# A change to a kernel

A Trainium2 kernel in Tile for eight cores. Each change is traced through the code before it is run; then its result is given, and at the end why.

## The inputs

From the reference program:

~~~python
kernel_name = 'mk_adj_resnorm_d1_adj_r2_177c25'
_drawn_inputs = setup_float32
def setup_float32(seed: int=0):
    np.random.seed(seed)
    _w = jnp.asarray
    def _rec_inputs():
        import jax
        import jax.numpy as jnp
        _gk = jax.random.key(0)
        x = -0.0002928 + 1 * jax.random.normal(jax.random.fold_in(_gk, 1), (4096, 256), jnp.float32)
        _a = jax.random.bernoulli(jax.random.fold_in(_gk, 2), 0.000976562, (4096, 4096))
        _a = jnp.logical_or(_a, jnp.eye(4096, dtype=bool))
        _af = _a.astype(jnp.float32)
        adj = _af
        return (x, adj)
    x, adj = _rec_inputs()
    def _L0_gnn_setup():
        import jax, jax.numpy as jnp
        import numpy as np
        N = 4096
        F_IN = 256
        F_OUT = 256
        DENSITY = 0.01
        key = jax.random.key(0)
        k_x, k_adj, k_w, k_b = jax.random.split(key, 4)
        input_features = jax.random.normal(k_x, (N, F_IN), dtype=jnp.float32)
        adj = (jax.random.uniform(k_adj, (N, N)) < DENSITY).astype(jnp.float32)
        idx = jnp.arange(N)
        adj = adj.at[idx, idx].set(1.0)
        W = jax.random.normal(k_w, (F_IN, F_OUT), dtype=jnp.float32) / np.sqrt(F_IN)
        b = jax.random.normal(k_b, (F_OUT,), dtype=jnp.float32) * 0.01
        return {'input_features': input_features, 'adj': adj, 'W': W, 'b': b}
    _L0_gnn_all = _L0_gnn_setup()
    _L0_gnn_in = {k: v for k, v in _L0_gnn_all.items() if k in ('W', 'b')}
    del _L0_gnn_all
    return {'x': x, 'adj': adj, 'L0_gnn_W': _L0_gnn_in['W'], 'L0_gnn_b': _L0_gnn_in['b']}
def setup_float32(seed=0):
    import zlib
    import numpy as np
    out = dict(_drawn_inputs(seed))
    spreads = {}
    factors = {'L0_gnn_b': 5.607}
    for name, (base, spread) in spreads.items():
        noise = np.random.default_rng([zlib.crc32(name.encode()), seed]).standard_normal(out[name].shape)
        drawn = base * np.exp(spread * noise) if base else spread * noise
        out[name] = jnp.asarray(drawn.astype(out[name].dtype))
    for name, factor in factors.items():
        out[name] = (out[name] * factor).astype(out[name].dtype)
    return out
def setup_inputs():
    return {k: jnp.asarray(v).astype(jnp.bfloat16) for k, v in setup_float32(0).items()}
~~~

## The kernel

This version passes the check below.

~~~python
import contextlib
import numpy as np
import concourse.bass as bass
from concourse import mybir
from concourse.libnrt import (
    PhysicalAddress,
    get_dma_mask_from_physical,
    logical_to_physical_core_id,
)
BF16 = mybir.dt.bfloat16
F32 = mybir.dt.float32
U32 = mybir.dt.uint32
ALU = mybir.AluOpType
ACTF = mybir.ActivationFunctionType
AX = mybir.AxisListType
ENG = mybir.EngineType
N, F = 4096, 256
ROWS = N // 8
XW = 2 * F + 2
def input_shard_spec():
    return {"adj": (("core_a", "core_b", "hbm"), None)}
def _phys(arm, rank):
    return logical_to_physical_core_id(
        arm.logical - arm.logical % 8 + rank, arm.node_id_4, trn_type="TRN2"
    )
def _target(arm, rank):
    phys = _phys(arm, rank)
    pa = PhysicalAddress.from_phys(phys)
    return dict(
        pid=pa.pnc,
        routing_id=pa.rid,
        dma_engine_mask=get_dma_mask_from_physical(arm.pa.phys, phys),
    )
def _incs(arm, rank):
    return bin(get_dma_mask_from_physical(_phys(arm, rank), arm.pa.phys)).count("1")
def kernel(tc, ins, outs):
    nc = tc.nc
    x, adj = ins["x"], ins["adj"]
    W, b = ins["L0_gnn_W"], ins["L0_gnn_b"]
    out = outs[0]
    cst = np.zeros((128, 128 + 2 + 8), np.float32)
    cst[:, :128] = np.eye(128)
    for i in range(128):
        cst[i, 128 + i % 2] = 1.0
        if i % 16 < 8:
            cst[i, 130 + i % 16] = 1.0
    spr = np.zeros((32, 512), np.float32)
    for c in range(32):
        for tau in range(2):
            for z in range(2):
                spr[c, (2 * tau + z) * 128 + 64 * tau + 2 * c + z] = 1.0
    cst_dram = nc.inline_tensor(cst, name="cst_c")
    spr_dram = nc.inline_tensor(spr, name="spr_c")
    with (
        tc.sbuf_pool(name="sb", bufs=1) as sb,
        tc.sbuf_pool(name="jk", bufs=2) as jk,
        tc.psum_pool(name="ps", bufs=1) as psp,
    ):
        xv = x[:, :].rearrange(
            "(q h s t c e) f -> s h q c t (e f)", h=2, q=4, s=2, t=4, c=32, e=2
        )
        av = adj[:, :].rearrange(
            "(r g a) (q h s w) -> r s h q a g w", r=2, g=8, a=32, h=2, q=4, s=2
        )
        units = [(0, 0, 0), (1, 0, 0), (0, 0, 1), (1, 0, 1), (0, 1, 0), (0, 1, 1), (1, 1, 0), (1, 1, 1)]
        X, B, AT = {}, {}, {}
        for s in range(2):
            for h in range(2):
                X[s, h] = sb.tile([128, 4, XW], BF16, name=f"X{s}{h}")
                AT[s, h] = sb.tile([128, 2, 4, 256], U32, name=f"AT{s}{h}")
        for u in units:
            B[u] = sb.tile([128, 8, 256], BF16, name="B%d%d%d" % u)
        cs = sb.tile([128, cst.shape[1]], F32, name="cs")
        sp = sb.tile([32, 512], F32, name="sp")
        idb = sb.tile([128, 128], BF16, name="idb")
        qsel = sb.tile([128, 4], BF16, name="qsel")
        xres = sb.tile([128, 4, F], BF16, name="xres")
        Wt = sb.tile([128, 2, F], BF16, name="Wt")
        bb = sb.tile([128, F], BF16, name="bb")
        wz = sb.tile([128, 512], BF16, name="wz")
        eps = sb.tile([128, 1], F32, name="eps")
        warm = sb.tile([128, 1], F32, name="warm")
        pd = sb.tile([128, 32], F32, name="pd")
        pdT = sb.tile([128, 32], F32, name="pdT")
        pdr = sb.tile([128, 32], F32, name="pdr")
        pdd = sb.tile([32, 8], F32, name="pdd")
        dsb = sb.tile([128, 16], F32, name="dsb")
        dTs = sb.tile([16, 128], F32, name="dTs")
        drv = sb.tile([16, 128], F32, name="drv")
        rdeg = [sb.tile([128, 2], F32, name=f"rdeg{r}") for r in range(2)]
        pieces = [(0, 0, 2), (1, 0, 1), (1, 1, 2)]
        gath = [
            sb.tile([128, 8, m1 - m0, F], BF16, name=f"gath{i}")
            for i, (r, m0, m1) in enumerate(pieces)
        ]
        yo = [
            sb.tile([128, m1 - m0, F], BF16, name=f"yo{i}") for i, (r, m0, m1) in enumerate(pieces)
        ]
        def load_x(s, h, eng, t0=0, t1=4):
            for q in range(4):
                eng.dma_start(
                    out=X[s, h][32 * q : 32 * q + 32, t0:t1, 1 : 2 * F + 1],
                    in_=xv[s][h][q][:, t0:t1],
                )
        def load_a(u, g0=0, g1=8):
            r, s, h = u
            for q in range(4):
                nc.sync.dma_start(
                    out=B[u][32 * q : 32 * q + 32, g0:g1, :], in_=av[r][s][h][q][:, g0:g1]
                )
        pid = nc.partition_id()
        is0 = pid == 0
        nc.vector.memset(X[0, 0][:, :, 0 : XW : XW - 1], 1.0)
        nc.vector.memset(X[0, 1][:, :, 0 : XW : XW - 1], 1.0)
        nc.vector.memset(wz[:], 0.0)
        nc.vector.memset(eps[:], 1e-5)
        nc.vector.memset(pd[:], 0.0)
        nc.vector.memset(qsel[:], 0.0)
        for q in range(4):
            nc.vector.memset(qsel[32 * q : 32 * q + 32, q : q + 1], 1.0)
        for sh in [(1, 0), (1, 1)]:
            nc.vector.memset(X[sh][:, :, 0 : XW : XW - 1], 1.0)
        nc.scalar.activation(warm[:], eps[:], ACTF.Sqrt, bias=eps[:, 0:1])
        load_a(units[0], 0, 4)
        load_a(units[0], 4, 8)
        load_a(units[1])
        load_a(units[2])
        load_a(units[3])
        load_x(1, 0, nc.sync)
        load_a(units[4])
        load_x(1, 1, nc.sync)
        for u in units[5:]:
            load_a(u)
        nc.sync.dma_start(out=cs[:], in_=cst_dram[:, :])
        nc.sync.dma_start(out=Wt[:], in_=W[:, :].rearrange("(h p) f -> p h f", p=128))
        nc.sync.dma_start(out=bb[:], in_=b[:].partition_broadcast(128))
        nc.sync.dma_start(out=sp[:], in_=spr_dram[:, :])
        xr = x[bass.ds(pid * ROWS, ROWS), :]
        nc.sync.dma_start(out=xres[:], in_=xr.rearrange("(m p) f -> p m f", p=128))
        acc = [psp.tile([128, 512], F32, name=f"acc{m}") for m in range(4)]
        dps = psp.tile([128, 16], F32, name="dps")
        dx = psp.tile([128, 256], F32, name="dx")
        zz = psp.tile([128, 2, F], F32, name="zz")
        tp = psp.tile([128, 4, 2, 128], BF16, name="tp")
        started = set()
        def compare(u, g0=0, g1=8):
            v = B[u][:, g0:g1, :].rearrange("p g w -> p (g w)")
            nc.vector.tensor_scalar(v, v, 0.0, None, op0=ALU.not_equal)
        def transp(u, t0=0, t1=4, g0=0, g1=8):
            r, s, h = u
            src = B[u][:].rearrange("p g w -> p (g w)").bitcast(U32)
            src = src.rearrange("p (g t c) -> p t g c", g=8, t=4)[:, t0:t1, g0:g1]
            dst = AT[s, h][:, r].rearrange("p t (g a) -> p t g a", a=32)[:, t0:t1, g0:g1]
            if t1 - t0 == 1:
                src, dst = src[:, 0], dst[:, 0]
            nc.vector.transpose(dst, src)
        def degact(h):
            v = AT[0, h][:].rearrange("p r t i -> p r (t i)").bitcast(BF16)
            v = v.rearrange("p r (t i z) -> p t z r i", t=4, z=2)
            for t in range(4):
                for z in range(2):
                    junk = jk.tile([128, 2, 256], BF16, name="junk")
                    n = 16 * h + 2 * t + z
                    nc.scalar.activation(
                        junk[:], v[:, t, z], ACTF.Copy, accum_out=pd[:, n : n + 1]
                    )
        def degpe(u):
            r, s, h = u
            for kk in range(2):
                for g in range(8):
                    nc.tensor.matmul(
                        dps[:, 2 * h + kk : 16 : 4],
                        lhsT=B[u][:, g, 128 * kk : 128 * kk + 128],
                        rhs=qsel[:],
                        start=(u == units[4] and kk == 0 and g == 0),
                        stop=(u == units[7] and kk == 1 and g == 7),
                        skip_group_check=True,
                    )
        def mains(u, ms=(0, 1)):
            r, s, h = u
            for t in range(4):
                lv = AT[s, h][:, r, t, :].bitcast(BF16).rearrange("p (m i z) -> p z m i", m=2, z=2)
                for z in range(2):
                    for m in ms:
                        st = (r, m) not in started
                        started.add((r, m))
                        nc.tensor.matmul(
                            acc[2 * r + m][:, z : z + F + 1],
                            lhsT=lv[:, z, m],
                            rhs=X[s, h][:, t, z * (F + 1) : (z + 1) * (F + 1)],
                            start=st,
                            stop=(s == 1 and h == 1 and t == 3 and z == 1),
                            skip_group_check=True,
                        )
        T = {}
        def tile1(nm, shape, dt=F32):
            T[nm] = sb.tile(shape, dt, name=nm)
            return T[nm]
        def evict(m):
            y = tile1(f"ybf{m}", [128, F], BF16)
            nc.scalar.copy(y[:], acc[m][:, 1 : F + 1])
        def rowsum(m):
            nc.vector.reduce_sum(
                tile1(f"rs{m}", [128, 1])[:], acc[m][:, 0 : F + 2 : F + 1], axis=AX.X
            )
        def flip(m):
            for h in range(2):
                nc.tensor.transpose(
                    tp[:, m, h, :], T[f"ybf{m}"][:, 128 * h : 128 * h + 128], idb[:]
                )
            nc.scalar.copy(tile1(f"yT{m}", [128, 2, 128], BF16)[:], tp[:, m])
        def wmul(m):
            for h in range(2):
                nc.tensor.matmul(
                    zz[:, m % 2, :],
                    lhsT=T[f"yT{m}"][:, h, :],
                    rhs=Wt[:, h, :],
                    start=(h == 0),
                    stop=(h == 1),
                    skip_group_check=True,
                )
        def bias(m):
            nc.vector.scalar_tensor_tensor(
                tile1(f"v{m}", [128, F])[:],
                bb[:],
                T[f"rs{m}"][:, 0:1],
                zz[:, m % 2, :],
                op0=ALU.mult,
                op1=ALU.add,
            )
        def resid(m):
            nc.vector.scalar_tensor_tensor(
                tile1(f"u{m}", [128, F])[:],
                T[f"v{m}"][:],
                rdeg[m // 2][:, m % 2 : m % 2 + 1],
                xres[:, m, :],
                op0=ALU.mult,
                op1=ALU.add,
            )
        def stats(m):
            nc.vector.bn_stats(tile1(f"st{m}", [128, 6])[:], T[f"u{m}"][:])
            nc.vector.bn_aggr(tile1(f"mv{m}", [128, 2])[:], T[f"st{m}"][:])
            nc.scalar.activation(
                tile1(f"sd{m}", [128, 1])[:], T[f"mv{m}"][:, 1:2], ACTF.Sqrt, bias=eps[:, 0:1]
            )
        def norm(m, dst):
            rstd = tile1(f"rstd{m}", [128, 1])
            nc.vector.reciprocal(rstd[:], T[f"sd{m}"][:])
            nc.vector.tensor_scalar(
                dst, T[f"u{m}"][:], T[f"mv{m}"][:, 0:1], rstd[:, 0:1], op0=ALU.subtract, op1=ALU.mult
            )
        ctx = contextlib.ExitStack()
        with ctx:
            ctx.enter_context(
                tc.manual_schedule(engines={ENG.PE, ENG.DVE, ENG.Activation, ENG.Pool})
            )
            load_x(0, 0, nc.gpsimd, 0, 2)
            load_x(0, 0, nc.gpsimd, 2, 4)
            load_x(0, 1, nc.gpsimd)
            cc = ctx.enter_context(
                tc.collective(
                    replica_groups=[list(range(8))],
                    shared_outs=[pdr[:], drv[:]] + [t[:] for t in gath],
                    sems=2 + len(pieces),
                )
            )
            def deg0_send():
                nc.vector.transpose(pdT[:], pd[:])
                inc = cc.remote_dma_broadcast_einops(
                    pdr[:], pdT[:], remote_sem=cc.sems[0], rearrange="R (S n) c -> S (R n) c"
                )
                cc.wait_inc(cc.sems[0], inc, acquire=[pdr[:]])
            def deg0_sum():
                nc.tensor.matmul(
                    dx[0:32, 0:8], lhsT=pdr[:], rhs=cs[:, 130:138], start=True, stop=True
                )
                nc.vector.tensor_copy(pdd[:], dx[0:32, 0:8])
            def deg0_spread():
                for n in range(4):
                    nc.tensor.matmul(
                        dx[:, 8:10],
                        lhsT=sp[:, 128 * n : 128 * n + 128],
                        rhs=pdd[:, n:8:4],
                        start=(n == 0),
                        stop=(n == 3),
                        skip_group_check=True,
                    )
                nc.vector.reciprocal(rdeg[0][:], dx[:, 8:10])
            def deg1_flip():
                nc.tensor.transpose(dx[0:16, 16:144], dsb[:], cs[:, 0:128])
                nc.vector.tensor_copy(dTs[:], dx[0:16, 16:144])
                inc = cc.remote_dma_broadcast_einops(
                    drv[:], dTs[:], remote_sem=cc.sems[1], rearrange="R (S n) c -> S (R n) c"
                )
                cc.wait_inc(cc.sems[1], inc, acquire=[drv[:]])
            def deg1_recv():
                nc.tensor.matmul(
                    dx[:, 12:14], lhsT=drv[:], rhs=cs[0:16, 128:130], start=True, stop=True
                )
                nc.vector.reciprocal(rdeg[1][:], dx[:, 12:14])
            def final_send(i):
                for arm in tc.SwitchCoreId([ENG.Pool], n=512):
                    rank = arm.logical % 8
                    if rank == 0:
                        cc.wait_entry_barrier(synchronizes=[gath[i][:]])
                        tot = sum(_incs(arm, o) for o in range(1, 8))
                        cc.wait_inc(cc.sems[2 + i], tot, acquire=[gath[i][:, 1:8]])
                    else:
                        cc.remote_dma(
                            gath[i][:, rank], yo[i][:], remote_sem=cc.sems[2 + i], **_target(arm, 0)
                        )
            ov = out[:, :].rearrange("(b m p) f -> m p b f", b=8, m=4)
            def store_own(i):
                r, m0, m1 = pieces[i]
                for m in range(m0, m1):
                    nc.scalar.dma_start(out=ov[2 * r + m][:, 0], in_=yo[i][:, m - m0], cond=is0)
            def store_rest(i):
                r, m0, m1 = pieces[i]
                for m in range(m0, m1):
                    nc.sync.dma_start(
                        out=ov[2 * r + m][:, 1:8], in_=gath[i][:, 1:8, m - m0], cond=is0
                    )
            U = units
            for _ in range(8):
                nc.tensor.matmul(
                    zz[:].rearrange("p m f -> p (m f)"),
                    lhsT=wz[:, 0:128],
                    rhs=wz[:],
                    start=True,
                    stop=True,
                )
            for g0 in (0, 4):
                compare(U[0], g0, g0 + 4)
                for t in range(4):
                    transp(U[0], t, t + 1, g0, g0 + 4)
                mains(U[0], (g0 // 4,))
            def prep(i):
                compare(U[i])
                transp(U[i], 0, 2)
                transp(U[i], 2, 4)
            for i in range(1, 4):
                prep(i)
                mains(U[i])
                if i % 2 == 1:
                    degact(i // 2)
            for i in range(4, 6):
                prep(i)
                degpe(U[i])
                mains(U[i])
            evict(0)
            evict(1)
            prep(6)
            degpe(U[6])
            mains(U[6], (0,))
            deg0_send()
            prep(7)
            nc.vector.tensor_copy(idb[:], cs[:, 0:128])
            mains(U[6], (1,))
            degpe(U[7])
            nc.vector.tensor_copy(dsb[:], dps[:])
            rowsum(0)
            rowsum(1)
            deg0_sum()
            mains(U[7], (0,))
            deg1_flip()
            flip(0)
            flip(1)
            deg0_spread()
            evict(2)
            mains(U[7], (1,))
            rowsum(2)
            wmul(0)
            wmul(1)
            flip(2)
            deg1_recv()
            evict(3)
            bias(0)
            bias(1)
            flip(3)
            resid(0)
            resid(1)
            rowsum(3)
            wmul(2)
            bias(2)
            stats(0)
            stats(1)
            wmul(3)
            bias(3)
            norm(0, yo[0][:, 0])
            norm(1, yo[0][:, 1])
            final_send(0)
            resid(2)
            resid(3)
            stats(2)
            stats(3)
            norm(2, yo[1][:, 0])
            final_send(1)
            norm(3, yo[2][:, 0])
            final_send(2)
            for i in range(3):
                store_own(i)
                store_rest(i)
~~~

## The check

Each version is built for the chip and then run in the instruction-level simulator with its race detector on. The run must end, and the outputs must be finite and agree with the reference within bounds. A version can fail by a data race, a semaphore race, a deadlock, NaN or inf, wrong values, a read of memory that it has not written, or a refusal by the build. The simulator fills memory that was never written with NaN and refuses most reads of bytes that still belong to an earlier tile. Tile gives a tile its slot at its first write; tiles of one tag take their slots in the order in which the code first writes them, while other ready work may be reordered; a deadlock over slots is found when the kernel is built.

## Change 1, to the kernel above

~~~diff
--- before.py
+++ after.py
@@ -38,19 +38,12 @@
     x, adj = ins["x"], ins["adj"]
     W, b = ins["L0_gnn_W"], ins["L0_gnn_b"]
     out = outs[0]
-    cst = np.zeros((128, 128 + 2 + 8), np.float32)
+    cst = np.zeros((128, 128 + 2 + 32), np.float32)
     cst[:, :128] = np.eye(128)
     for i in range(128):
         cst[i, 128 + i % 2] = 1.0
-        if i % 16 < 8:
-            cst[i, 130 + i % 16] = 1.0
-    spr = np.zeros((32, 512), np.float32)
-    for c in range(32):
-        for tau in range(2):
-            for z in range(2):
-                spr[c, (2 * tau + z) * 128 + 64 * tau + 2 * c + z] = 1.0
+        cst[i, 130 + i % 32] = 1.0
     cst_dram = nc.inline_tensor(cst, name="cst_c")
-    spr_dram = nc.inline_tensor(spr, name="spr_c")
     with (
         tc.sbuf_pool(name="sb", bufs=1) as sb,
         tc.sbuf_pool(name="jk", bufs=2) as jk,
@@ -62,7 +55,7 @@
         av = adj[:, :].rearrange(
             "(r g a) (q h s w) -> r s h q a g w", r=2, g=8, a=32, h=2, q=4, s=2
         )
-        units = [(0, 0, 0), (1, 0, 0), (0, 0, 1), (1, 0, 1), (0, 1, 0), (0, 1, 1), (1, 1, 0), (1, 1, 1)]
+        units = [(r, s, h) for s in range(2) for h in range(2) for r in range(2)]
         X, B, AT = {}, {}, {}
         for s in range(2):
             for h in range(2):
@@ -71,7 +64,7 @@
         for u in units:
             B[u] = sb.tile([128, 8, 256], BF16, name="B%d%d%d" % u)
         cs = sb.tile([128, cst.shape[1]], F32, name="cs")
-        sp = sb.tile([32, 512], F32, name="sp")
+        sp = sb.tile([128, 512], F32, name="sp")
         idb = sb.tile([128, 128], BF16, name="idb")
         qsel = sb.tile([128, 4], BF16, name="qsel")
         xres = sb.tile([128, 4, F], BF16, name="xres")
@@ -83,19 +76,14 @@
         pd = sb.tile([128, 32], F32, name="pd")
         pdT = sb.tile([128, 32], F32, name="pdT")
         pdr = sb.tile([128, 32], F32, name="pdr")
-        pdd = sb.tile([32, 8], F32, name="pdd")
-        dsb = sb.tile([128, 16], F32, name="dsb")
+        pdrT = sb.tile([128, 32], F32, name="pdrT")
+        pds = sb.tile([128, 8], F32, name="pds")
+        dsb = sb.tile([128, 128], F32, name="dsb")
         dTs = sb.tile([16, 128], F32, name="dTs")
-        drv = sb.tile([16, 128], F32, name="drv")
+        drv = sb.tile([128, 128], F32, name="drv")
         rdeg = [sb.tile([128, 2], F32, name=f"rdeg{r}") for r in range(2)]
-        pieces = [(0, 0, 2), (1, 0, 1), (1, 1, 2)]
-        gath = [
-            sb.tile([128, 8, m1 - m0, F], BF16, name=f"gath{i}")
-            for i, (r, m0, m1) in enumerate(pieces)
-        ]
-        yo = [
-            sb.tile([128, m1 - m0, F], BF16, name=f"yo{i}") for i, (r, m0, m1) in enumerate(pieces)
-        ]
+        gath = [sb.tile([128, 8, F], BF16, name=f"gath{m}") for m in range(4)]
+        yo = [sb.tile([128, F], BF16, name=f"yo{m}") for m in range(4)]
         def load_x(s, h, eng, t0=0, t1=4):
             for q in range(4):
                 eng.dma_start(
@@ -110,16 +98,17 @@
                 )
         pid = nc.partition_id()
         is0 = pid == 0
-        nc.vector.memset(X[0, 0][:, :, 0 : XW : XW - 1], 1.0)
-        nc.vector.memset(X[0, 1][:, :, 0 : XW : XW - 1], 1.0)
         nc.vector.memset(wz[:], 0.0)
+        for sh in X:
+            nc.vector.memset(X[sh][:, :, 0 : XW : XW - 1], 1.0)
         nc.vector.memset(eps[:], 1e-5)
         nc.vector.memset(pd[:], 0.0)
         nc.vector.memset(qsel[:], 0.0)
         for q in range(4):
             nc.vector.memset(qsel[32 * q : 32 * q + 32, q : q + 1], 1.0)
-        for sh in [(1, 0), (1, 1)]:
-            nc.vector.memset(X[sh][:, :, 0 : XW : XW - 1], 1.0)
+        nc.vector.memset(dsb[:], 0.0)
+        nc.vector.memset(drv[:], 0.0)
+        nc.vector.memset(sp[:], 0.0)
         nc.scalar.activation(warm[:], eps[:], ACTF.Sqrt, bias=eps[:, 0:1])
         load_a(units[0], 0, 4)
         load_a(units[0], 4, 8)
@@ -128,13 +117,13 @@
         load_a(units[3])
         load_x(1, 0, nc.sync)
         load_a(units[4])
+        load_a(units[5])
         load_x(1, 1, nc.sync)
-        for u in units[5:]:
-            load_a(u)
+        load_a(units[6])
+        load_a(units[7])
         nc.sync.dma_start(out=cs[:], in_=cst_dram[:, :])
         nc.sync.dma_start(out=Wt[:], in_=W[:, :].rearrange("(h p) f -> p h f", p=128))
         nc.sync.dma_start(out=bb[:], in_=b[:].partition_broadcast(128))
-        nc.sync.dma_start(out=sp[:], in_=spr_dram[:, :])
         xr = x[bass.ds(pid * ROWS, ROWS), :]
         nc.sync.dma_start(out=xres[:], in_=xr.rearrange("(m p) f -> p m f", p=128))
         acc = [psp.tile([128, 512], F32, name=f"acc{m}") for m in range(4)]
@@ -197,8 +186,7 @@
             T[nm] = sb.tile(shape, dt, name=nm)
             return T[nm]
         def evict(m):
-            y = tile1(f"ybf{m}", [128, F], BF16)
-            nc.scalar.copy(y[:], acc[m][:, 1 : F + 1])
+            nc.scalar.copy(tile1(f"ybf{m}", [128, F], BF16)[:], acc[m][:, 1 : F + 1])
         def rowsum(m):
             nc.vector.reduce_sum(
                 tile1(f"rs{m}", [128, 1])[:], acc[m][:, 0 : F + 2 : F + 1], axis=AX.X
@@ -219,21 +207,20 @@
                     stop=(h == 1),
                     skip_group_check=True,
                 )
+        def rd(m):
+            return rdeg[m // 2][:, m % 2 : m % 2 + 1]
         def bias(m):
-            nc.vector.scalar_tensor_tensor(
-                tile1(f"v{m}", [128, F])[:],
-                bb[:],
-                T[f"rs{m}"][:, 0:1],
-                zz[:, m % 2, :],
-                op0=ALU.mult,
-                op1=ALU.add,
+            rr = tile1(f"rr{m}", [128, 1])
+            nc.vector.tensor_tensor(rr[:], T[f"rs{m}"][:], rd(m), op=ALU.mult)
+            nc.gpsimd.scalar_tensor_tensor(
+                tile1(f"q{m}", [128, F])[:], bb[:], rr[:, 0:1], xres[:, m, :], op0=ALU.mult, op1=ALU.add
             )
         def resid(m):
             nc.vector.scalar_tensor_tensor(
                 tile1(f"u{m}", [128, F])[:],
-                T[f"v{m}"][:],
-                rdeg[m // 2][:, m % 2 : m % 2 + 1],
-                xres[:, m, :],
+                zz[:, m % 2, :],
+                rd(m),
+                T[f"q{m}"][:],
                 op0=ALU.mult,
                 op1=ALU.add,
             )
@@ -243,25 +230,37 @@
             nc.scalar.activation(
                 tile1(f"sd{m}", [128, 1])[:], T[f"mv{m}"][:, 1:2], ACTF.Sqrt, bias=eps[:, 0:1]
             )
-        def norm(m, dst):
+        def norm_dve(m):
             rstd = tile1(f"rstd{m}", [128, 1])
             nc.vector.reciprocal(rstd[:], T[f"sd{m}"][:])
             nc.vector.tensor_scalar(
-                dst, T[f"u{m}"][:], T[f"mv{m}"][:, 0:1], rstd[:, 0:1], op0=ALU.subtract, op1=ALU.mult
+                yo[m][:], T[f"u{m}"][:], T[f"mv{m}"][:, 0:1], rstd[:, 0:1], op0=ALU.subtract, op1=ALU.mult
+            )
+        def norm_act(m):
+            rstd = tile1(f"rstd{m}", [128, 1])
+            nm = tile1(f"nm{m}", [128, 1])
+            nc.vector.reciprocal(rstd[:], T[f"sd{m}"][:])
+            nc.vector.scalar_tensor_tensor(
+                nm[:], T[f"mv{m}"][:, 0:1], -1.0, rstd[:], op0=ALU.mult, op1=ALU.mult
+            )
+            nc.scalar.activation(
+                yo[m][:], T[f"u{m}"][:], ACTF.Identity, bias=nm[:, 0:1], scale=rstd[:, 0:1]
             )
         ctx = contextlib.ExitStack()
         with ctx:
             ctx.enter_context(
                 tc.manual_schedule(engines={ENG.PE, ENG.DVE, ENG.Activation, ENG.Pool})
             )
-            load_x(0, 0, nc.gpsimd, 0, 2)
-            load_x(0, 0, nc.gpsimd, 2, 4)
-            load_x(0, 1, nc.gpsimd)
+            for h in range(2):
+                for t in range(4):
+                    nc.gpsimd.dma_start(
+                        out=X[0, h][:, t, 1 : 2 * F + 1], in_=xv[0][h][:, :, t, :]
+                    )
             cc = ctx.enter_context(
                 tc.collective(
                     replica_groups=[list(range(8))],
                     shared_outs=[pdr[:], drv[:]] + [t[:] for t in gath],
-                    sems=2 + len(pieces),
+                    sems=6,
                 )
             )
             def deg0_send():
@@ -270,56 +269,39 @@
                     pdr[:], pdT[:], remote_sem=cc.sems[0], rearrange="R (S n) c -> S (R n) c"
                 )
                 cc.wait_inc(cc.sems[0], inc, acquire=[pdr[:]])
-            def deg0_sum():
-                nc.tensor.matmul(
-                    dx[0:32, 0:8], lhsT=pdr[:], rhs=cs[:, 130:138], start=True, stop=True
-                )
-                nc.vector.tensor_copy(pdd[:], dx[0:32, 0:8])
             def deg0_spread():
                 for n in range(4):
                     nc.tensor.matmul(
-                        dx[:, 8:10],
+                        dx[:, 0:2],
                         lhsT=sp[:, 128 * n : 128 * n + 128],
-                        rhs=pdd[:, n:8:4],
+                        rhs=pds[:, n:8:4],
                         start=(n == 0),
                         stop=(n == 3),
                         skip_group_check=True,
                     )
-                nc.vector.reciprocal(rdeg[0][:], dx[:, 8:10])
             def deg1_flip():
-                nc.tensor.transpose(dx[0:16, 16:144], dsb[:], cs[:, 0:128])
-                nc.vector.tensor_copy(dTs[:], dx[0:16, 16:144])
+                nc.tensor.transpose(dx[:, 128:256], dsb[:], cs[:, 0:128])
+                nc.scalar.copy(dTs[:], dx[0:16, 128:256])
                 inc = cc.remote_dma_broadcast_einops(
-                    drv[:], dTs[:], remote_sem=cc.sems[1], rearrange="R (S n) c -> S (R n) c"
-                )
-                cc.wait_inc(cc.sems[1], inc, acquire=[drv[:]])
+                    drv[0:16, :], dTs[:], remote_sem=cc.sems[1], rearrange="R (S n) c -> S (R n) c"
+                )
+                cc.wait_inc(cc.sems[1], inc, acquire=[drv[0:16, :]])
             def deg1_recv():
                 nc.tensor.matmul(
-                    dx[:, 12:14], lhsT=drv[:], rhs=cs[0:16, 128:130], start=True, stop=True
-                )
-                nc.vector.reciprocal(rdeg[1][:], dx[:, 12:14])
-            def final_send(i):
+                    dx[:, 4:6], lhsT=drv[:], rhs=cs[:, 128:130], start=True, stop=True
+                )
+            def send(m):
                 for arm in tc.SwitchCoreId([ENG.Pool], n=512):
                     rank = arm.logical % 8
                     if rank == 0:
-                        cc.wait_entry_barrier(synchronizes=[gath[i][:]])
+                        cc.wait_entry_barrier(synchronizes=[gath[m][:]])
                         tot = sum(_incs(arm, o) for o in range(1, 8))
-                        cc.wait_inc(cc.sems[2 + i], tot, acquire=[gath[i][:, 1:8]])
+                        cc.wait_inc(cc.sems[2 + m], tot, acquire=[gath[m][:, 1:8]])
                     else:
                         cc.remote_dma(
-                            gath[i][:, rank], yo[i][:], remote_sem=cc.sems[2 + i], **_target(arm, 0)
+                            gath[m][:, rank], yo[m][:], remote_sem=cc.sems[2 + m], **_target(arm, 0)
                         )
             ov = out[:, :].rearrange("(b m p) f -> m p b f", b=8, m=4)
-            def store_own(i):
-                r, m0, m1 = pieces[i]
-                for m in range(m0, m1):
-                    nc.scalar.dma_start(out=ov[2 * r + m][:, 0], in_=yo[i][:, m - m0], cond=is0)
-            def store_rest(i):
-                r, m0, m1 = pieces[i]
-                for m in range(m0, m1):
-                    nc.sync.dma_start(
-                        out=ov[2 * r + m][:, 1:8], in_=gath[i][:, 1:8, m - m0], cond=is0
-                    )
             U = units
             for _ in range(8):
                 nc.tensor.matmul(
@@ -347,56 +329,67 @@
                 prep(i)
                 degpe(U[i])
                 mains(U[i])
-            evict(0)
-            evict(1)
+            deg0_send()
             prep(6)
             degpe(U[6])
             mains(U[6], (0,))
-            deg0_send()
-            prep(7)
+            evict(0)
+            mains(U[6], (1,))
+            evict(1)
+            compare(U[7])
+            transp(U[7], 0, 2)
+            transp(U[7], 2, 4)
             nc.vector.tensor_copy(idb[:], cs[:, 0:128])
-            mains(U[6], (1,))
+            flip(0)
             degpe(U[7])
-            nc.vector.tensor_copy(dsb[:], dps[:])
+            nc.scalar.copy(dsb[:, 0:16], dps[:])
+            for n in range(4):
+                nc.gpsimd.tensor_copy(
+                    sp[:, 128 * n + 64 * (n // 2) + n % 2 : 128 * n + 64 * (n // 2) + 64 : 2],
+                    cs[:, 130:162],
+                )
+            nc.vector.transpose(pdrT[:], pdr[:])
+            nc.vector.tensor_tensor(pds[:], pdrT[:, 0:8], pdrT[:, 16:24], op=ALU.add)
             rowsum(0)
             rowsum(1)
-            deg0_sum()
             mains(U[7], (0,))
             deg1_flip()
-            flip(0)
+            deg0_spread()
+            nc.vector.reciprocal(rdeg[0][:], dx[:, 0:2])
+            bias(0)
+            bias(1)
+            wmul(0)
             flip(1)
-            deg0_spread()
             evict(2)
             mains(U[7], (1,))
-            rowsum(2)
-            wmul(0)
             wmul(1)
             flip(2)
             deg1_recv()
-            evict(3)
-            bias(0)
-            bias(1)
-            flip(3)
             resid(0)
             resid(1)
-            rowsum(3)
-            wmul(2)
-            bias(2)
             stats(0)
             stats(1)
+            nc.vector.reciprocal(rdeg[1][:], dx[:, 4:6])
+            rowsum(2)
+            bias(2)
+            evict(3)
+            norm_act(0)
+            send(0)
+            flip(3)
+            wmul(2)
+            rowsum(3)
+            bias(3)
+            norm_act(1)
+            send(1)
+            resid(2)
+            stats(2)
             wmul(3)
-            bias(3)
-            norm(0, yo[0][:, 0])
-            norm(1, yo[0][:, 1])
-            final_send(0)
-            resid(2)
             resid(3)
-            stats(2)
             stats(3)
-            norm(2, yo[1][:, 0])
-            final_send(1)
-            norm(3, yo[2][:, 0])
-            final_send(2)
-            for i in range(3):
-                store_own(i)
-                store_rest(i)
+            norm_dve(2)
+            send(2)
+            norm_dve(3)
+            send(3)
+            for m in range(4):
+                nc.sync.dma_start(out=ov[m][:, 0], in_=yo[m][:], cond=is0)
+                nc.sync.dma_start(out=ov[m][:, 1:8], in_=gath[m][:, 1:8], cond=is0)
~~~

### Trace

1. Hunks in order.
 - `cst` widens to 162 columns with `cst[i, 130 + i % 32]`. `spr` and its DRAM tensor go.
 - `units` becomes s, h, r order.
 - `sp` is [128, 512]. `pdd` goes, and `pdrT` and `pds` arrive. `dsb` and `drv` become [128, 128].
 - `gath` and `yo` become one tile per m.
 - Memsets are added for `dsb`, `drv` and `sp`, and the loads are reordered.
 - `bias` now uses DVE for `rr` and Pool for `q`. `resid` reads `zz` directly. `norm` splits into `norm_dve` and `norm_act`.
 - The X[0,h] loads become eight DMAs, and `sems=6`.
 - The degree path uses `dx[:, 0:2]`, `dx[:, 4:6]` and `dx[:, 128:256]`. The tail is reordered into four sends, and all stores go on SP.

2. Units. The list is (0,0,0), (1,0,0), (0,0,1), (1,0,1), (0,1,0), (1,1,0), (0,1,1), (1,1,1). Is an accumulator evicted early? `acc[0]` and `acc[1]` need r=0, whose last unit is now U[6]. `evict(0)` follows `mains(U[6], (0,))` and `evict(1)` follows `mains(U[6], (1,))`. `acc[2]` and `acc[3]` end with U[7], and `evict(2)` and `evict(3)` follow their halves. `degact` still runs after i=1 and i=3, both s=0. In `degpe`, the start flag is on U[4] and stop on U[7], the first and last s=1 units. That single start clears the bank; the columns of the other groups are disjoint and overwrite on their first write. Closed.

3. X loads. `out=X[0, h][:, t, 1 : 2 * F + 1]` is [128, 512]. `xv[0][h][:, :, t, :]` is q, c, (e f), so [4, 32, 512]. Both hold 65536 elements in the same order: partition 32q+c receives row pair c of q. The DRAM strides of q (1024 rows) and c (2 rows) do not merge. The SBUF side keeps partitions in dim 0 alone, as the Trainium skill demands for DMA. Could the builder refuse unequal ranks? No printed line decides this, and the Trainium skill does not say. It stays a risk. The columns written, 1..512, miss the ones at columns 0 and 513, and all four X tiles are still memset.

4. First degree half. `pd[32q+c, 16h+2t+z]` is transposed in 32×32 blocks to partition 32q+16h+2t+z, which is 16S+n with S=2q+h. The broadcast leaves `pdr[16R+n, c]`. The new `pdrT[32b+c, k]` equals `pdr[32b+k, c]`. Columns 0:8 are R=2b and columns 16:24 are R=2b+1, so `pds[32b+c, n]` sums two senders. The matmul sums over b.

5. Spread matrix. For n=0 the slice is 0:64:2, 32 elements. For n=1 it is 129:192:2, that is 129..191, 32 elements. For n=3 it is 449:512:2, the last being 511. The source `cs[:, 130:162]` has 32 columns. Thus `sp[32b+c, 128n+64(n//2)+2c+n%2]` is 1, the same position as in `spr`. With `pds[:, n:8:4]`, column j gives t = tau + 2j and w = 128j + p. The remaining cells come from `nc.vector.memset(sp[:], 0.0)`. The Pool copies touch SBUF only and wait for the `cs` load through Tile. The values agree.

6. Second degree half. `dsb` is zeroed, then ACT writes `dsb[:, 0:16]` from `dps` after `degpe(U[7])`. The transpose gives [128, 128] in `dx[:, 128:256]`, and rows 0:16 go to `dTs`. Row 4q+2h+kk is 2S+kk, so `drv[0:16]` receives rows 2R+kk. `deg1_recv` reads all 128 rows; rows 16..127 hold the memset zeros, so `cs[:, 128:130]` adds nothing from them. No unwritten read.

7. Can a peer's write to `drv` meet the local `nc.vector.memset(drv[:], 0.0)`? The memset is traced before `tc.collective`, which names `drv[:]` in `shared_outs`. The ready signals for those buffers belong to the entry of that context, after the memset in the trace. A peer's write needs that entry. The body of the collective is not printed, so a small doubt remains. The later read has `acquire=[drv[0:16, :]]` for the remote rows and Tile's DVE-to-PE dependency for the rest.

8. PSUM banks. Four `acc`, `dps`, `dx`, `zz` (2048 bytes) and `tp` (2048 bytes) make eight. In `dx`, the transpose, the four-matmul spread group and `deg1_recv` are issued one after another on PE, and none is open across another's start. A later start clears bits, not data, so `dx[:, 0:2]` survives for its reciprocal. Accesses of different engines to the bank of one tile are serialized by Tile.

9. `zz` reuse. PE order is wmul 0, wmul 1, wmul 2, wmul 3. `resid(0)` is traced before `wmul(2)`, and `resid(1)` before `wmul(3)`. Each group closes with its h=1 matmul before another start. The start of `wmul(1)` leaves `zz[:, 0]` data intact.

10. Arithmetic. The old form was u = (bb·rs + zz)·rdeg + xres. The new form is q = bb·(rs·rdeg) + xres, u = zz·rdeg + q. Equal. The Pool operands `bb`, `rr`, `xres`, `q` are all SBUF, so Pool's PSUM ban is met. `resid` takes one PSUM tensor, `zz`, with `q` in SBUF. `bias(0)` comes after `reciprocal(rdeg[0])`, and `bias(2)` after `reciprocal(rdeg[1])` and `rowsum(2)`. `norm_act` gives u·rstd − mean·rstd with `nm` = mean·(−1)·rstd. `Identity` is a different function from Sqrt, but table loads are placed when the kernel is built.

11. Deadlock. Within a core every wait points backward in the code: `flip(0)` needs `evict(0)` and `idb`, both earlier; `wmul(1)` needs `flip(1)`, earlier; `flip(3)` needs `evict(3)`, earlier. Across cores, each core sends its degree data before waiting for it. Rank 0's Pool waits in `send(0)` before `q3`, which delays its own m=3. The other ranks send all four pieces without needing later data from rank 0, so the wait ends.

12. Semaphores. Indices 0 and 1 serve degrees and `2 + m` gives 2..5, matching `sems=6`. Each has one wait with its own total: seven senders for a gather. No index is reused.

13. Sends and stores. `gath[m][:, rank]` and `yo[m][:]` are both [128, 256]. `ov[m][:, 1:8]` is [128, 7, 256], as is `gath[m][:, 1:8]`. `ov[m][:, 0]` takes `yo[m]`, written by either norm. The stores carry `cond=is0`, and on rank 0 the `acquire` orders the gathered reads.

14. Weighing. The index algebra of the new degree path, the unit order, the PSUM groups and the semaphores all close. The riskiest new access is the peers' write to the memset `drv`, closed by `shared_outs=[pdr[:], drv[:]]` on a context entered after the memset. The other doubt is the unequal rank of the X load, where element count and order agree. The forecast is a pass.

Verdict before the run: it passes the check (chance of passing: 75 in 100).

### Result

The version was refused by the build.

~~~text
ValueError: I-529: Engine Pool is invalid for TensorScalarPtr instruction. Must be DVE. A scalar_tensor_tensor runs only on the Vector engine (DVE), and the compiler refuses the program. Use nc.vector.scalar_tensor_tensor
~~~

## Trying a fix

Message I-529 says that engine Pool is invalid for a TensorScalarPtr instruction and that a scalar_tensor_tensor runs only on DVE. Change 1 rewrote bias(m) so that q{m} = bb · rr + xres is issued by `nc.gpsimd.scalar_tensor_tensor(`, with rr[:, 0:1] as the per-partition scalar. Its operands are all in SBUF, so Pool's ban on PSUM is met, but this engine does not take the instruction at all. The other scalar_tensor_tensor calls, in resid and norm_act, are on nc.vector already, and Pool's other compute is tensor_copy. A repair can issue the q{m} step on DVE. The rr multiply, q{m} and resid reading zz directly can all stay; only the engine of this one line is the fault.

~~~diff
--- before.py
+++ after.py
@@ -213,5 +213,5 @@
             rr = tile1(f"rr{m}", [128, 1])
             nc.vector.tensor_tensor(rr[:], T[f"rs{m}"][:], rd(m), op=ALU.mult)
-            nc.gpsimd.scalar_tensor_tensor(
+            nc.vector.scalar_tensor_tensor(
                 tile1(f"q{m}", [128, F])[:], bb[:], rr[:, 0:1], xres[:, m, :], op0=ALU.mult, op1=ALU.add
             )
~~~

DVE accepts this instruction elsewhere in the kernel, and bb, rr, xres and q{m} all start at partition 0. In DVE order each q{m} follows its rr and precedes its resid, so no wait points forward, and the space is unchanged. What remains is a fault that the refusal hid: the X load with three dimensions against two, the memset of drv before peers write it, or the reordered sends. The index algebra and bank order of these close, so a pass is likely. Chance of passing: 82 in 100.

The patched version passed the check.

The run confirms that the one-word patch cures the fault: I-529 is gone, and with `q{m}` on DVE the check passes, though the patched version was not run on a chip. It orders nothing beyond DVE's own queue, but it gives up the part of the change that put this step on Pool and any overlap with DVE there. The other hunks passed only together, so none of them is proven alone.

## Why change 1 failed

Legality on an engine has at least two parts: the memories that the engine can reach, and the operations that it takes. `scalar_tensor_tensor` fails the second part on Pool, whatever its shapes, values and memories, so `bias(0)` to `bias(3)` all carry the fault. The rule comes from the build's message. Before the change `bias` and `resid` both issued the operation on `nc.vector`, which kept these lines legal.

On a chip. The build refuses this version, so no program exists and nothing reaches a chip.

The trace in hindsight. Step 10 went wrong. It wrote "The Pool operands `bb`, `rr`, `xres`, `q` are all SBUF, so Pool's PSUM ban is met" and took that as the whole question of legality. It tested the memories and never asked whether Pool takes the operation. In the kernel before the change each `scalar_tensor_tensor` was on `nc.vector`, so the diff brought in a pairing of operation and engine that no printed line of the kernel supported. That called for a marked risk, which step 14 did not list.

Step 11 is also false where it has rank 0's Pool wait in `send(0)` for the other ranks' pieces, which it says delays m=3. `cc.wait_inc` without `block_collective=True` itself holds no engine here; this core's later accesses of the buffers in `acquire=` wait. The conclusion of no deadlock does not depend on it.

The doubts over the X load's unequal rank (steps 3 and 14) and over the `drv` memset (steps 7 and 14) concern lines that the repair leaves alone, and the patched version passes with them.

To carry over. When a change moves an instruction from `nc.vector` to `nc.gpsimd`, check that the operation itself is allowed on Pool, apart from whether its operands avoid PSUM; `scalar_tensor_tensor` is allowed only on DVE.
